# A change to a kernel

A Trainium2 kernel in raw Bass. Each change is traced through the code before it is run; then its result is given, and at the end why.

## The inputs

From the reference program:

~~~python
kernel_name = 'mk_conv_preact_d4_conv_nhwc768_r4_536b5c'
~~~

The reference program's inputs, by name, type and shape:

~~~text
x: float32 [1, 16, 16, 192]
L0_conv_qkv_w: float32 [192, 576]
L0_conv_qkv_b: float32 [576]
L0_conv_proj_w: float32 [192, 192]
L0_conv_proj_b: float32 [192]
L0_conv_rel_pos_h: float32 [31, 16]
L0_conv_rel_pos_w: float32 [31, 16]
L1_conv_wq: float32 [192, 192]
L1_conv_bq: float32 [192]
L1_conv_wk: float32 [192, 192]
L1_conv_bk: float32 [192]
L1_conv_wv: float32 [192, 192]
L1_conv_bv: float32 [192]
L1_conv_wo: float32 [192, 192]
L1_conv_bo: float32 [192]
L1_conv_attn_biases: float32 [12, 2]
L1_conv_ln1_g: float32 [192]
L1_conv_ln1_b: float32 [192]
L1_conv_ln3_g: float32 [192]
L1_conv_ln3_b: float32 [192]
L1_conv_w1: float32 [192, 768]
L1_conv_b1: float32 [768]
L1_conv_w2: float32 [768, 192]
L1_conv_b2: float32 [192]
L2_conv_registers: float32 [16, 192]
L2_conv_qkv_w: float32 [576, 192]
L2_conv_qkv_b: float32 [576]
L2_conv_out_w: float32 [192, 192]
L2_conv_out_b: float32 [192]
L3_conv_qkv_w: float32 [576, 192]
L3_conv_qkv_b: float32 [576]
L3_conv_proj_w: float32 [192, 192]
L3_conv_proj_b: float32 [192]
L3_conv_rel_pos_h: float32 [63, 16]
L3_conv_rel_pos_w: float32 [63, 16]
~~~

## The kernel

This version passes the check below. Parts that the changes do not touch are left out, as marked.

~~~python
from contextlib import ExitStack
import numpy as np
import concourse.bass as bass
from concourse import mybir
from concourse.alu_op_type import AluOpType as ALU
ACT = mybir.ActivationFunctionType
AX = mybir.AxisListType
F32 = mybir.dt.float32
F32R = mybir.dt.float32r
BF16 = mybir.dt.bfloat16
SIDE = 16
T = SIDE * SIDE
C = 192
CC = 96
NC = C // CC
HD = 16
NH = C // HD
HPC = CC // HD
P = 128
NG = 3
GH = 4
NPR = 6
DMA_WARM = (16, 24, 18, 22)
AHEAD = 7
NREG = 16
FF = 768
FM = FF // P
KEY0 = NREG
REG1 = KEY0 + T
KW = REG1 + 32
WINDOW = NREG + (SIDE // 2 + 3) * SIDE
GN_GROUP = C // 32
GN_EPS = 1e-5
LN_EPS = 1e-5
NREL = 2 * SIDE - 1
QK_SCALE = HD ** -0.5
MASKED = -2.0 ** 100
LAYERS = 4
REL_LAYERS = (0, 3)
TERMS = ((0, 0), (0, 1), (1, 2))
Q2 = NG * P
VEC = {name: 2 * n for n, name in enumerate(
    [f"bk{l}" for l in range(LAYERS)] + ["bkp"]
    + [f"{v}{l}" for l in range(LAYERS) for v in ("bq", "bo")] + ["bqp", "ln1g", "ln1b", "ln3g", "ln3b", "b2"])}
SCALED = ("w0", "w2", "w1", "wp", "w3")
def build(nc, a, out):
    with ExitStack() as ctx:
        def sb(name, shape, dt=F32):
            return ctx.enter_context(nc.sbuf_tensor(name, shape, dt))
        def key_column(l):
            return Q2 if l in REL_LAYERS else C
        def ps(name, shape):
            return ctx.enter_context(nc.psum_tensor(name, shape, F32))
        X = sb("X", [CC, NC, T])
        XN = sb("XN", [CC, NC, T])
        FL = sb("FL", [CC, NC, T])
        DV = sb("DV", [CC, NC, T])
        SQ = sb("SQ", [CC, NC, T])
        EPS = sb("EPS", [P, 1])
        VE = sb("VE", [CC, T])
        Y0 = sb("Y0", [CC, T])
        YN = sb("YN", [CC, T])
        QF = sb("QF", [CC, NC, T])
        KF = sb("KF", [CC, NC, T])
        QH = sb("QH", [CC, NC, T], F32R)
        QL = sb("QL", [CC, NC, T], F32R)
        KH = sb("KH", [CC, NC, T], F32R)
        KL = sb("KL", [CC, NC, T], F32R)
        QD = sb("QD", [P, NG, T])
        QHL = sb("QHL", [P, NG, T], F32R)
        QB = sb("QB", [P, 2, NG, T], BF16)
        QC = sb("QC", [P, 2 * NG, SIDE, SIDE], BF16)
        QR = sb("QR", [P, NG, T])
        Q1 = sb("Q1", [64, NG, T], BF16)
        RF = [sb(f"RF{i}", [CC, NC, T]) for i in range(2)]
        RH = sb("RH", [P, NG, T], F32R)
        RL = sb("RL", [P, NG, T], F32R)
        QS = [sb(f"QS{i}", [P, NH, T], F32R) for i in range(2)]
        KS = sb("KS", [P, NH, KW], F32R)
        VX = sb("VX", [P, 2, NH, 32])
        VR = sb("VR", [P, NH, 32])
        PR = sb("PR", [P, NPR, 2 * T])
        PG = [sb(f"PG{i}", [P, T]) for i in range(2)]
        NM = [sb(f"NM{i}", [P, 2, P], F32R) for i in range(2)]
        MT = [sb(f"MT{i}", [P, T], F32R) for i in range(2)]
        U = [sb(f"U{i}", [P, T]) for i in range(2)]
        LD = [sb(f"LD{i}", [P, T]) for i in range(2)]
        RD = [sb(f"RD{i}", [P, T]) for i in range(2)]
        O = [sb(f"O{i}", [P, T]) for i in range(NG)]
        STAT = sb("STAT", [CC, NC, 6])
        MS = sb("MS", [CC, NC, 2])
        GM = sb("GM", [CC, NC, 2])
        GT = sb("GT", [CC, 6, NC])
        WQKV = [sb(f"WQKV{l}", [CC, NC, key_column(l) + 2 * C]) for l in range(LAYERS)]
        WP = sb("WP", [CC, NC, 2 * C])
        WO = [sb(f"WO{l}", [P, NG, C]) for l in range(LAYERS)]
        VB = sb("VB", [P, LAYERS, C])
# ... lines 98 to 100 left out
        VECS = sb("VECS", [CC, 2 * len(VEC)])
        QBIAS = sb("QBIAS", [P, len(REL_LAYERS), NG])
        RELT = sb("RELT", [P, 4, GH * 32])
        RELB = sb("RELB", [P, 3, 4, GH * 32], BF16)
        ROPE = sb("ROPE", [CC, 2, T])
        GAVG = sb("GAVG", [CC, CC])
        ONESC = sb("ONESC", [CC, CC])
        HOT = sb("HOT", [P, T])
        MASK = sb("MASK", [P, T])
        BSEL = sb("BSEL", [P, P])
        PCOL = sb("PCOL", [P, 3])
        ABT = sb("ABT", [P, 2, NH])
        ABH = sb("ABH", [P, 2, NH], F32R)
        ABL = sb("ABL", [P, 2, NH])
        ABS = sb("ABS", [P, 3, NH])
        REGT = sb("REGT", [CC, NC, P])
        KRF = sb("KRF", [CC, NC, NREG])
        KRH = sb("KRH", [CC, NC, NREG], F32R)
        KRL = sb("KRL", [CC, NC, NREG], F32R)
        VRB = sb("VRB", [P, C])
        WARM = sb("WARM", [P, 512], BF16)
        IDF = sb("IDF", [P, P])
        IDR = sb("IDR", [P, P], F32R)
        SELM = sb("SELM", [P, GH, P], F32R)
        SELR = sb("SELR", [P, GH, 32])
        RINGS = [[ps(f"RING{r}{i}", [P, 512]) for i in range(2)] for r in range(2)]
        PA = ps("PA", [P, 512])
        PB = ps("PB", [P, 512])
        PC = [ps(f"PC{i}", [P, 512]) for i in range(2)]
        def hidden(m):
            return PR[:, m // 2, m % 2 * T:(m % 2 + 1) * T]
        RING_OF = {"v": 0, "kr": 0, "vr": 0, "m": 0, "q": 1, "r": 1, "e": 1, "f": 1}
        def ring_order(l):
            found = [("v", l, 0)] + ([("kr", 0, 0), ("vr", 0, 0)] if l == 0 else [])
            found += [("m", l, h) for h in range(NH)]
            found += [("q", l, 0)] if l in REL_LAYERS else []
            for h in range(NH):
                if l == 2 and h % GH == 0:
                    found.append(("r", l, h // GH))
                found.append(("e", l, h))
            if l == 1:
                found += [("f", l, m) for m in range(FM // 2)]
            return found
        def readers(kind, l, i):
            return {"v": [("v", 2)], "m": [("max", i + 1)], "e": [("probs", i + 1)], "r": [("reg probs", i + 1)],
                    "f": [("hid", 2 * i + 2)], "kr": [("kr f", NC)], "q": [("qf", NG)], "vr": [("vr", 1)]}[kind]
        uses = [[], []]
        for l in range(LAYERS):
            for use in ring_order(l):
                uses[RING_OF[use[0]]].append(use)
        number = {use: n for ring in uses for n, use in enumerate(ring)}
        def rel_psum(w, b):
            if w == 0:
                return PC[b][0:64, 0:NG * P].rearrange("p (r g c) -> p g r c", r=SIDE // 2, g=NG)
            return PC[b][64:128, 0:NG * P].rearrange("p (c g r) -> p g r c", c=SIDE // 2, g=NG)
        def q_psum(l, g):
            return PA[:, g * T:(g + 1) * T] if g < 2 else slot("q", l, 0)[:, 0:T]
        def rel_part(tile, w, b):
            if w == 0:
                return tile[0:64, :, :].rearrange("p g (b r c) -> p b g r c", b=2, r=SIDE // 2)[:, b]
            return tile[64:128, :, :].rearrange("p g (r b c) -> p b g r c", r=SIDE, b=2)[:, b]
        def slot(*use):
            return RINGS[RING_OF[use[0]]][number[use] % 2]
# ... lines 164 to 174 left out
                  "ab rows", "mask rows", "k scaled", "rel b0", "rel r", "rel b1", "rel b2", "idr", "sels",
                  "stored", "hid psum", "hid", "ff psum"]
        signals = {name: {l: count for l in range(LAYERS)} for name, count in {
            "channel stats": NC, "channel means": NC, "stats": 2, "gstats": 1, "ve": 1, "y0": 1, "xn": 2, "k psum": 1, "v psum": 1, "k stack": 3 * 16, "max psum": NH, "max": NH, "v": 2, "mt psum": NG, "mt": NG,
            "scores": NH, "probs": NH, "pv": NH, "u": NG, "d psum": NG, "rd": NG, "o": NG, "y psum": 1}.items()}
        signals |= {name: {l: 1 if l == 1 else NC for l in range(LAYERS)} for name in ("kh", "kl")}
        signals |= {"q psum": {0: NG, 1: 1, 2: 1, 3: NG}, "q plain": {1: 1}, "k plain": {1: 1}, "qf": {0: NG, 1: 1, 2: 0, 3: NG},
                    "qh": {0: 1, 1: 1, 2: NC, 3: 1}, "ql": {0: 1, 1: 1, 2: NC, 3: 1},
                    "q stack": {0: 2 * 16, 1: 3 * 16, 2: 3 * 16, 3: 2 * 16}}
        signals |= {"kf": {1: 1}}
        signals |= {"x": {l: 3 * NC if l == 1 else NC for l in range(LAYERS)}}
        signals |= {name: {l: count for l in REL_LAYERS} for name, count in {
            "q b0": 2, "q r": 1, "q b1": 1, "q1": 1, "q b2": 1, "q cols": 2, "rel psum": 4, "rel h": 4, "rel l": 4,
            "rel stack": 2 * 16}.items()}
        signals |= {name: {t: count for t in (1, 3)} for name, count in {
            "ln mean": 1, "dev": 2, "sq": 2, "ln var psum": 1, "ln ve": 1, "ln ln": 1, "ln y0": 1, "ln t": 2, "ni": 2}.items()}
# ... lines 191 to 193 left out
        sems = {name: ctx.enter_context(nc.semaphore(name.replace(" ", "_"))) for name in names}
        def sem(name):
            return sems[name]
        def upto(name, l, count):
            return sems[name], sum(c for k, c in signals[name].items() if k < l) + count
        def loaded(eng, *what):
            for name in what:
                eng.wait_ge(sem(f"{name} loaded"), 16)
        def vec(name, i):
            return VECS[:, VEC[name] + i:VEC[name] + i + 1]
# ... lines 204 to 206 left out
            def load(wanted):
                for name, tile, src in wanted:
                    dst = tile[:, :, :] if len(tile.shape) == 3 else tile[:, :]
                    sync.dma_start(dst, a[src]).then_inc(sem(f"{name} loaded"), 16)
            load(loads)
            for l in range(LAYERS):
                def move(signal, stack, src, done):
                    sync.wait_ge(*upto(signal, l, signals[signal][l]))
                    sync.dma_start(stack.bitcast(F32), src.bitcast(F32)).then_inc(sem(done), 16)
# ... lines 216 to 257 left out
            def scale_keys(name, w, first=C):
                loaded(pool, name)
                g.tensor_scalar(w[:, :, first:first + C], w[:, :, first:first + C], QK_SCALE, None, ALU.mult)\
                    .then_inc(sem("k scaled"), 1)
                pool.wait_ge(sem("k scaled"), 2 + SCALED.index(name))
# ... lines 263 to 291 left out
        def _(act):
            n = [0]
            def link(ins):
                n[0] += 1
                ins.then_inc(sem("act chain"), 1)
                act.wait_ge(sem("act chain"), n[0])
            A = nc.scalar.activation
            def rel_parts():
                loaded(act, "relt")
                A(RELB[:, 0], RELT[:, :, :], ACT.Copy).then_inc(sem("rel b0"), 1)
                A(RELB[0:64, 2], RELT[0:64, :, :], ACT.Copy).then_inc(sem("rel b0"), 1)
                act.wait_ge(sem("rel r"), 1)
                A(RELB[:, 1], RELT[:, :, :], ACT.Copy).then_inc(sem("rel b1"), 1)
            def rsqrt_gn(l):
                act.wait_ge(*upto("ve", l, 1))
                link(A(GT[:, 1, :], GT[:, 0, :], ACT.Ln))
                A(GT[:, 2, :], GT[:, 1, :], ACT.Exp, scale=-0.5).then_inc(sem("y0"), 1)
            def layer_norm(t):
# ... lines 310 to 312 left out
                act.wait_ge(*upto("ln var psum", t, 1))
                A(Y0[:, :], PB[0:CC, 0:T], ACT.Ln, bias=EPS[0:CC, :]).then_inc(sem("ln ln"), 1)
                act.wait_ge(*upto("ln ln", t, 1))
                A(Y0[:, :], Y0[:, :], ACT.Exp, scale=-0.5).then_inc(sem("ln y0"), 1)
                g, b = ("ln1g", "ln1b") if t == 1 else ("ln3g", "ln3b")
                for i in range(NC):
                    act.wait_ge(*upto("ln t", t, i + 1))
                    A(XN[:, i, :], SQ[:, i, :], ACT.Identity, bias=vec(b, i), scale=vec(g, i))\
                        .then_inc(sem("ni"), 1)
            def queries_keys(l):
                if l == 1:
                    act.wait_ge(*upto("qf", 1, 1))
                    A(QH[:, :, :], QF[:, :, :], ACT.Copy).then_inc(sem("qh"), 1)
                if l == 2:
                    act.wait_ge(*upto("q psum", l, 1))
                    for i in range(NC):
                        A(QH[:, i, :], PA[0:CC, i * T:(i + 1) * T], ACT.Identity, bias=vec("bq2", i))\
                            .then_inc(sem("qh"), 1)
                if l in REL_LAYERS:
                    if l == 0:
                        loaded(act, "qbias")
                    for g in range(NG):
                        act.wait_ge(*upto("q psum", l, max(g + 1, 2)))
                        A(QD[:, g, :], q_psum(l, g), ACT.Identity, bias=QBIAS[:, REL_LAYERS.index(l), g:g + 1])\
                            .then_inc(sem("qf"), 1)
                    act.wait_ge(*upto("qf", l, NG))
                    A(QB[:, 0], QD[:, :, :], ACT.Copy).then_inc(sem("q b0"), 1)
                    A(QB[64:128, 1], QD[64:128, :, :], ACT.Copy).then_inc(sem("q b0"), 1)
                if l != 1:
                    act.wait_ge(*upto("k psum", l, 1))
                    for i in range(NC):
                        A(KH[:, i, :], PB[0:CC, i * T:(i + 1) * T], ACT.Identity, bias=vec(f"bk{l}", i))\
                            .then_inc(sem("kh"), 1)
                if l in REL_LAYERS:
                    act.wait_ge(*upto("q r", l, 1))
                    A(QB[64:128, 0], QR[64:128, :, :], ACT.Copy).then_inc(sem("q b1"), 1)
                    act.wait_ge(*upto("q b1", l, 1))
                    A(cols(0), rows(0), ACT.Copy).then_inc(sem("q cols"), 1)
                    act.wait_ge(*upto("q b2", l, 1))
                    A(cols(1), rows(1), ACT.Copy).then_inc(sem("q cols"), 1)
                    for w in range(2):
                        for b in range(2):
                            act.wait_ge(*upto("rel psum", l, 2 * w + b + 1))
                            A(rel_part(RH, w, b), rel_psum(w, b), ACT.Copy).then_inc(sem("rel h"), 1)
            def cols(pair):
                return QC[:, pair * NG:(pair + 1) * NG, :, :]
            def rows(pair):
                return QB[:, pair].rearrange("p g (r c) -> p g c r", r=SIDE)
            def maxima(l, g):
                act.wait_ge(*upto("mt psum", l, g + 1))
                if g >= 2:
                    act.wait_ge(*upto("scores", l, GH * (g - 1)))
                A(MT[g % 2][:, :], PA[:, 0:T], ACT.Copy).then_inc(sem("mt"), 1)
            def probs(l, h):
                act.wait_ge(*upto("scores", l, h + 1))
                if h >= NPR:
                    act.wait_ge(*upto("pv", l, h - NPR + 1))
                A(PR[:, h % NPR, :], slot("e", l, h)[:, :], ACT.Exp).then_inc(sem("probs"), 1)
            def reg_probs(l, g):
                act.wait_ge(*upto("reg psum", l, g + 1))
                if g >= 2:
                    act.wait_ge(*upto("pv", l, GH * (g - 1)))
                A(PG[g % 2][:, :], slot("r", l, g)[:, 0:T], ACT.Exp).then_inc(sem("reg probs"), 1)
            def recip(l, g):
                act.wait_ge(*upto("d psum", l, g + 1))
                if g >= 2:
                    act.wait_ge(*upto("o", l, g - 1))
                link(A(LD[g % 2][:, :], PC[g % 2][:, T:2 * T], ACT.Ln))
                A(RD[g % 2][:, :], LD[g % 2][:, :], ACT.Exp, scale=-1.0).then_inc(sem("rd"), 1)
# ... lines 382 to 414 left out
                            .then_inc(sem("hid"), 1)
                    act.preload_act_table_set("natural_log_exp_and_others")
        @block.vector
        def _(dve):
            n = [0]
            def link(ins):
                n[0] += 1
                ins.then_inc(sem("dve chain"), 1)
                dve.wait_ge(sem("dve chain"), n[0])
            V = nc.vector
            def selectors():
                dve.wait_ge(sem("ident"), 1)
                V.tensor_copy(IDR[:, :], IDF[:, :]).then_inc(sem("idr"), 1)
                V.tensor_copy(SELM[:, :, :], IDF[:, 0:GH, None].to_broadcast([P, GH, P])).then_inc(sem("sels"), 1)
            def reg_selector():
                dve.wait_ge(sem("backgrounds"), 1)
                V.tensor_copy(SELR[:, :, 0:NREG], IDF[:, 0:GH, None].to_broadcast([P, GH, NREG]))\
                    .then_inc(sem("sels"), 1)
            def rel_parts():
                dve.wait_ge(sem("rel b0"), 2)
                V.tensor_tensor(RELT[:, :, :], RELT[:, :, :], RELB[:, 0], ALU.subtract).then_inc(sem("rel r"), 1)
                dve.wait_ge(sem("rel b1"), 1)
                V.tensor_tensor(RELB[64:128, 2], RELT[64:128, :, :], RELB[64:128, 1], ALU.subtract)\
                    .then_inc(sem("rel b2"), 1)
            def bias_cols():
                loaded(dve, "abt", "pcol")
                r = slice(64, 128)
                link(V.tensor_copy(ABH[r], ABT[r]))
                link(V.tensor_tensor(ABL[r], ABT[r], ABH[r].bitcast(F32), ALU.subtract))
                link(V.tensor_scalar(ABS[r, 0:2], ABH[r].bitcast(F32), PCOL[r, 0:1], None, ALU.mult))
                link(V.scalar_tensor_tensor(out=ABS[r, 0:2], in0=ABL[r], scalar=PCOL[r, 1:2], in1=ABS[r, 0:2],
                                            op0=ALU.mult, op1=ALU.add))
                V.tensor_tensor(ABS[r, 2], ABS[r, 0], ABS[r, 1], ALU.subtract).then_inc(sem("ab cols"), 1)
            def group_norm(l, dst):
                for i in range(NC):
                    if l:
                        dve.wait_ge(*upto("x", l - 1, signals["x"][l - 1] - NC + i + 1))
                    V.bn_stats(STAT[:, i, :], X[:, i, :]).then_inc(sem("channel stats"), 1)
                for i in range(NC):
                    dve.wait_ge(*upto("channel stats", l, i + 1))
                    V.bn_aggr(MS[:, i, :], STAT[:, i, :]).then_inc(sem("channel means"), 1)
                for i in range(NC):
                    dve.wait_ge(*upto("channel means", l, i + 1))
                    V.scalar_tensor_tensor(out=MS[:, i, 1:2], in0=MS[:, i, 0:1], scalar=MS[:, i, 0:1],
                                           in1=MS[:, i, 1:2], op0=ALU.mult, op1=ALU.add)\
                        .then_inc(sem("stats"), 1)
                dve.wait_ge(*upto("gstats", l, 1))
                link(V.tensor_copy(GM[:, :, :], PA[0:CC, 0:2 * NC].rearrange("p (i s) -> p i s", i=NC)))
                link(V.tensor_tensor(GT[:, 3, :], GM[:, :, 0], GM[:, :, 0], ALU.mult))
                V.scalar_tensor_tensor(out=GT[:, 0, :], in0=GM[:, :, 1], scalar=GN_EPS, in1=GT[:, 3, :],
                                       op0=ALU.add, op1=ALU.subtract).then_inc(sem("ve"), 1)
                dve.wait_ge(*upto("y0", l, 1))
                link(V.tensor_tensor(GT[:, 3, :], GT[:, 2, :], GT[:, 2, :], ALU.mult))
                link(V.scalar_tensor_tensor(out=GT[:, 4, :], in0=GT[:, 3, :], scalar=-0.5, in1=GT[:, 0, :],
                                            op0=ALU.mult, op1=ALU.mult))
                link(V.scalar_tensor_tensor(out=GT[:, 5, :], in0=GT[:, 4, :], scalar=1.5, in1=GT[:, 2, :],
                                            op0=ALU.add, op1=ALU.mult))
                for i in range(NC):
                    V.tensor_scalar(dst[:, i, :], X[:, i, :], GM[:, i, 0:1], GT[:, 5, i:i + 1],
                                    ALU.subtract, ALU.mult).then_inc(sem("xn"), 1)
            def layer_norm(t):
                dve.wait_ge(*upto("ln mean", t, 1))
# ... lines 477 to 479 left out
                dve.wait_ge(*upto("ln ln", t, 1))
                V.tensor_scalar(VE[:, :], PB[0:CC, 0:T], LN_EPS, None, ALU.add).then_inc(sem("ln ve"), 1)
                dve.wait_ge(*upto("ln ve", t, 1))
                dve.wait_ge(*upto("ln y0", t, 1))
                link(V.tensor_tensor(YN[:, :], Y0[:, :], Y0[:, :], ALU.mult))
                link(V.scalar_tensor_tensor(out=YN[:, :], in0=YN[:, :], scalar=-0.5, in1=VE[:, :],
# ... lines 486 to 490 left out
            def hi_lo(src, hi, lo, src_ready, hi_signal, hi_ready, lo_signal):
                dve.wait_ge(*src_ready)
                V.tensor_copy(hi, src).then_inc(sem(hi_signal), 1)
                dve.wait_ge(*hi_ready)
                V.tensor_tensor(lo, src, hi.bitcast(F32), ALU.subtract).then_inc(sem(lo_signal), 1)
            def turned(part, psum, bias, ready):
                dve.wait_ge(*ready)
                for i in range(NC):
                    V.scalar_tensor_tensor(out=RF[part][:, i, :], in0=psum[0:CC, i * T:(i + 1) * T],
                                           scalar=vec(bias, i), in1=ROPE[:, part, :], op0=ALU.add, op1=ALU.mult)\
                        .then_inc(sem("dve chain"), 1)
                    n[0] += 1
            def rotated(dst, done):
                dve.wait_ge(sem("dve chain"), n[0])
                V.tensor_tensor(dst[:, :, :], RF[0][:, :, :], RF[1][:, :, :], ALU.add).then_inc(sem(done), 1)
            def queries_keys(l):
                def low_part(lo, psum, hi, bias, ready, done):
                    dve.wait_ge(*upto(ready, l, NC))
                    for i in range(NC):
                        V.scalar_tensor_tensor(out=lo[:, i, :], in0=psum[0:CC, i * T:(i + 1) * T],
                                               scalar=vec(bias, i), in1=hi[:, i, :].bitcast(F32), op0=ALU.add,
                                               op1=ALU.subtract).then_inc(sem(done), 1)
                if l == 1:
                    loaded(dve, "rope")
                    turned(0, PA, "bq1", upto("q plain", 1, 1))
                    turned(1, PC[0], "bqp", upto("q psum", 1, 1))
                    rotated(QF, "qf")
                    dve.wait_ge(*upto("qf", 1, 1))
                    turned(0, PB, "bk1", upto("k plain", 1, 1))
                    dve.wait_ge(*upto("qh", 1, 1))
                    V.tensor_tensor(QL[:, :, :], QF[:, :, :], QH[:, :, :].bitcast(F32), ALU.subtract)\
                        .then_inc(sem("ql"), 1)
                    turned(1, PC[1], "bkp", upto("k psum", 1, 1))
                    rotated(KF, "kf")
                    hi_lo(KF[:, :, :], KH[:, :, :], KL[:, :, :], upto("kf", 1, 1), "kh", upto("kh", 1, 1), "kl")
                else:
                    if l == 2:
                        low_part(QL, PA, QH, "bq2", "qh", "ql")
                    else:
                        dve.wait_ge(*upto("qf", l, NG))
                        V.tensor_copy(QHL[:, :, :], QD[:, :, :]).then_inc(sem("qh"), 1)
                        dve.wait_ge(*upto("q b0", l, 2))
                        V.tensor_tensor(QR[:, :, :], QD[:, :, :], QB[:, 0], ALU.subtract).then_inc(sem("q r"), 1)
                        dve.wait_ge(*upto("q r", l, 1))
                        V.tensor_copy(Q1[:, :, :], QR[0:64, :, :]).then_inc(sem("q1"), 1)
                        dve.wait_ge(*upto("q1", l, 1))
                        V.tensor_tensor(QB[0:64, 1], QR[0:64, :, :], Q1[:, :, :], ALU.subtract)\
                            .then_inc(sem("q b2"), 1)
                        V.tensor_tensor(QHL[64:128, :, :], QD[64:128, :, :], QHL[64:128, :, :].bitcast(F32),
                                        ALU.subtract).then_inc(sem("ql"), 1)
                    low_part(KL, PB, KH, f"bk{l}", "kh", "kl")
                dve.wait_ge(*upto("v psum", l, 1))
                if l == 0:
                    dve.wait_ge(sem("backgrounds"), 2)
                    loaded(dve, "vb")
                for c in range(2):
                    V.tensor_tensor(VX[:, c, :, 0:HD],
                                    slot("v", l, 0)[:, c * C:(c + 1) * C].rearrange("p (h d) -> p h d", h=NH),
                                    VB[:, l, :].rearrange("p (h d) -> p h d", h=NH), ALU.add)\
                        .then_inc(sem("v"), 1)
                if l in REL_LAYERS:
                    for w in range(2):
                        for b in range(2):
                            dve.wait_ge(*upto("rel h", l, 2 * w + b + 1))
                            V.tensor_tensor(rel_part(RL, w, b), rel_psum(w, b), rel_part(RH, w, b).bitcast(F32),
                                            ALU.subtract).then_inc(sem("rel l"), 1)
            def maximum(l, h):
                g = h // GH
                if g >= 2 and h % GH == 0:
                    dve.wait_ge(*upto("mt psum", l, g - 1))
                dve.wait_ge(*upto("max psum", l, h + 1))
                n_keys = WINDOW if l == 2 else T
                V.tensor_reduce(NM[g % 2][:, :, h % GH],
                                slot("m", l, h)[:, 0:2 * n_keys].rearrange("p (q k) -> p q k", q=2),
                                AX.X, ALU.max, negate=True).then_inc(sem("max"), 1)
            def unnormalised(l, g):
                dve.wait_ge(*upto("pv", l, GH * (g + 1)))
                if g >= 2:
                    dve.wait_ge(*upto("o", l, g - 1))
                V.tensor_copy(U[g % 2][:, :], PC[g % 2][:, 0:T]).then_inc(sem("u"), 1)
            def normalised(l, g):
                dve.wait_ge(*upto("rd", l, g + 1))
                link(V.scalar_tensor_tensor(out=LD[g % 2][:, :], in0=PC[g % 2][:, T:2 * T], scalar=-1.0,
                                            in1=RD[g % 2][:, :], op0=ALU.mult, op1=ALU.mult))
                link(V.scalar_tensor_tensor(out=LD[g % 2][:, :], in0=LD[g % 2][:, :], scalar=2.0,
                                            in1=RD[g % 2][:, :], op0=ALU.add, op1=ALU.mult))
                V.tensor_tensor(O[g][:, :], LD[g % 2][:, :], U[g % 2][:, :], ALU.mult).then_inc(sem("o"), 1)
# ... lines 578 to 581 left out
                V.tensor_tensor(VRB[:, :], slot("vr", 0, 0)[:, 0:C], VB[:, 2, :], ALU.add).then_inc(sem("vr"), 1)
                dve.wait_ge(sem("vr"), 1)
# ... lines 584 to 589 left out
                                    ALU.mult).then_inc(sem("vr"), 1)
                    V.tensor_copy(VR[q, j:NH:GH, HD:32], PCOL[q, 2:3, None].to_broadcast([32, NG, HD]))\
                        .then_inc(sem("vr"), 1)
# ... lines 593 to 634 left out
        def _(pe):
            M = nc.tensor.matmul
            def keep_warm(bank, n):
                for _ in range(n):
                    M(bank, WARM[:, 0:P], WARM[:, :], start=True, stop=True)
            def take(*use):
                if number[use] >= 2:
                    former = uses[RING_OF[use[0]]][number[use] - 2]
                    for name, count in readers(*former):
                        pe.wait_ge(*upto(name, former[1], count))
                return slot(*use)
            def project(psum, w, c0, src, ready, n_ready):
                for m in range(NC):
                    for k in range(NC):
                        pe.wait_ge(ready, n_ready)
                        ins = M(psum[0:CC, m * T:(m + 1) * T], w[:, k, c0 + m * CC:c0 + (m + 1) * CC], src[:, k, :],
                                start=(k == 0), stop=(k == NC - 1))
                return ins
            def relative(l):
                pe.wait_ge(sem("rel b1"), 1)
                pe.wait_ge(sem("rel b2"), 1)
                pe.wait_ge(*upto("q b1", l, 1))
                pe.wait_ge(*upto("q b2", l, 1))
                for w in range(2):
                    if w == 1:
                        pe.wait_ge(*upto("q cols", l, 2))
                    table = 2 * REL_LAYERS.index(l) + w
                    for i in range(SIDE):
                        out = PC[i // 8][64 * w:64 * w + 64, i % 8 * NG * SIDE:(i % 8 + 1) * NG * SIDE]
                        for t, (qp, tp) in enumerate(TERMS):
                            lhsT = RELB[:, tp, table, (SIDE - 1 - i) * GH:(NREL - i) * GH]
                            q = QB[:, qp, :, i * SIDE:(i + 1) * SIDE] if w == 0 else QC[:, qp * NG:(qp + 1) * NG, i, :]
                            ins = M(out.rearrange("p (g c) -> p g c", g=NG), lhsT, q, start=(t == 0),
                                    stop=(t == len(TERMS) - 1))
                        if i % 8 == 7:
                            ins.then_inc(sem("rel psum"), 1)
            def for_maxima(l, h):
                s = take("m", l, h)
                for q in range(2):
                    if l == 2:
                        keys = slice(0, WINDOW) if q == 0 else slice(REG1 + NREG - WINDOW, REG1 + NREG)
                    else:
                        keys = slice(KEY0, REG1)
                    n_keys = keys.stop - keys.start
                    ins = M(s[:, q * n_keys:(q + 1) * n_keys], QS[l % 2][:, h, q * P:(q + 1) * P], KS[:, h, keys],
                            start=True, stop=True)
                ins.then_inc(sem("max psum"), 1)
            def turn_maxima(l, g):
                pe.wait_ge(*upto("max", l, GH * (g + 1)))
                if g == 0:
                    pe.wait_ge(sem("idr"), 1)
                    pe.wait_ge(sem("sels"), 1)
                else:
                    pe.wait_ge(*upto("mt", l, g))
                for q in range(2):
                    ins = M(PA[:, q * P:(q + 1) * P], NM[g % 2][:, q, :], IDR[:, :], start=True, stop=True)
                ins.then_inc(sem("mt psum"), 1)
            def reg_scores(l, g):
                s = take("r", l, g)
                pe.wait_ge(sem("sels"), 2)
                pe.wait_ge(*upto("mt", l, g + 1))
                for j in range(GH):
                    dst = s[32 * j:32 * j + 32, 0:T]
                    M(dst, KS[:, GH * g + j, REG1:KW].bitcast(F32), QS[l % 2][:, GH * g + j, :].bitcast(F32),
                      start=True, stop=False)
                    ins = M(dst, SELR[:, j, :], MT[g % 2][:, :].bitcast(F32), start=False, stop=True)
                ins.then_inc(sem("reg psum"), 1)
            def scores(l, h):
                s = take("e", l, h)
                pe.wait_ge(*upto("mt", l, h // GH + 1))
                for k in range(2):
                    dst = s[:, k * T:(k + 1) * T]
                    M(dst, KS[:, h, KEY0 + k * P:KEY0 + (k + 1) * P], QS[l % 2][:, h, :], start=True, stop=False)
                    ins = M(dst, SELM[:, h % GH, :], MT[h // GH % 2][:, :], start=False, stop=True)
                ins.then_inc(sem("scores"), 1)
# ... lines 710 to 715 left out
                        pe.wait_ge(sem("vr"), 1 + 2 * GH)
# ... lines 717 to 727 left out
            def row_sums(l, g):
                if l == 0 and g == 0:
                    loaded(pe, "bsel")
                pe.wait_ge(*upto("u", l, g + 1))
                M(PC[g % 2][:, T:2 * T], BSEL[:, :], U[g % 2][:, :], start=True, stop=True)\
                    .then_inc(sem("d psum"), 1)
            def out_project(l, g):
                if g == 0:
                    loaded(pe, f"wo{l}")
                pe.wait_ge(*upto("o", l, g + 1))
                for m in range(NC):
                    ins = M(PB[0:CC, m * T:(m + 1) * T], WO[l][:, g, m * CC:(m + 1) * CC], O[g][:, :],
                            start=(g == 0 and m == 0), stop=(g == NG - 1), skip_group_check=True)
                if g == NG - 1:
                    ins.then_inc(sem("y psum"), 1)
# ... lines 743 to 756 left out
            def layer_norm(t, free, ready, n_ready):
                pe.wait_ge(ready, n_ready)
                for k in range(NC):
                    ins = M(PA[0:CC, 0:T], ONESC[:, :], FL[:, k, :], start=(k == 0), stop=(k == NC - 1))
                ins.then_inc(sem("ln mean"), 1)
                keep_warm(free, 4)
                for k in range(NC):
                    pe.wait_ge(*upto("sq", t, k + 1))
                    ins = M(PB[0:CC, 0:T], ONESC[:, :], SQ[:, k, :], start=(k == 0), stop=(k == NC - 1))
                ins.then_inc(sem("ln var psum"), 1)
                keep_warm(free, 18)
            def take_free(l):
                pe.wait_ge(*upto("probs", l, NH - 1))
                return slot("e", l, NH - 2)[:, :]
            pe.wait_ge(sem("warm"), 1)
            for l in range(LAYERS):
# ... lines 773 to 778 left out
                    .then_inc(sem("gstats"), 1)
# ... lines 780 to 786 left out
                if l in REL_LAYERS:
                    for g in range(NG):
                        dst = q_psum(l, g) if g < 2 else take("q", l, 0)[:, 0:T]
                        for k in range(NC):
                            pe.wait_ge(*ready)
                            ins = M(dst, WQKV[l][:, k, g * P:(g + 1) * P], XN[:, k, :], start=(k == 0),
                                    stop=(k == NC - 1))
                        ins.then_inc(sem("q psum"), 1)
                else:
                    last = project(PA, WQKV[l], 0, XN, *ready)
                    if l == 1:
                        last.then_inc(sem("q plain"), 1)
                        loaded(pe, "wp")
                        last = project(PC[0], WP, 0, XN, *ready)
                    last.then_inc(sem("q psum"), 1)
                pe.wait_ge(sem("k scaled"), 2 + SCALED.index("wp" if l == 1 else f"w{l}"))
                last = project(PB, WQKV[l], key_column(l), XN, *ready)
                if l == 1:
                    last.then_inc(sem("k plain"), 1)
                    last = project(PC[1], WP, C, XN, *ready)
                last.then_inc(sem("k psum"), 1)
                s = take("v", l, 0)
                for c in range(2):
# ... lines 810 to 874 left out
                        pe.wait_ge(sem("hid"), c + 1)
# ... lines 876 to 879 left out
def layouts(inp):
# ... lines 881 to 884 left out
    def qk_order(l, w):
        q = w[..., np.tile(order2, (1, 2)).reshape(Q2)] if l in REL_LAYERS else w[..., order]
        return np.concatenate([q, w[..., C + order], w[..., 2 * C:]], -1)
    def chunks(w):
        return np.ascontiguousarray(w.reshape(NC, CC, -1).transpose(1, 0, 2))
    def column(v):
        return v.reshape(NC, CC).T
    def by_quadrant(w):
        padded = np.zeros((NG, GH, 32, C), f32)
        padded[:, :, :HD] = w.reshape(NG, GH, HD, C)
        return np.ascontiguousarray(padded.transpose(1, 2, 0, 3).reshape(P, NG, C))
    def swapped(w):
        return w.reshape(*w.shape[:-1], NH, 2, HD // 2)[..., ::-1, :].reshape(w.shape)
    def toeplitz(rel):
        t = np.zeros((2, HD, GH, 32, GH), f32)
        for j in range(GH):
            t[:, :, j, :NREL, j] = rel[:NREL][::-1].T
        return t.reshape(P, GH * 32)
    L = {k: np.asarray(v) for k, v in inp.items()}
# ... lines 904 to 935 left out
    group = np.arange(CC) // GN_GROUP
# ... lines 937 to 959 left out
def kernel(**inputs):
    import concourse.bacc as bacc
    from concourse.bass_utils import run_bass_kernel_spmd
    nc = bacc.Bacc("TRN2", target_bir_lowering=False, num_devices=1)
    arrays = layouts(inputs)
    args = {name: nc.dram_tensor(f"in_{name}", v.shape, F32, kind="ExternalInput").ap() for name, v in arrays.items()}
    out = nc.dram_tensor("out_xT", (CC, NC, T), F32, kind="ExternalOutput").ap()
    build(nc, args, out)
    r = run_bass_kernel_spmd(nc, [{f"in_{name}": v for name, v in arrays.items()}], core_ids=[0])
    got = r.results[0]["out_xT"]
    return got.transpose(2, 1, 0).reshape(1, SIDE, SIDE, C)
~~~

## The check

Each version is built for the chip and then run in the instruction-level simulator with its race detector on. The run must end, and the outputs must be finite and agree with the reference within bounds. A version can fail by a data race, a semaphore race, a deadlock, NaN or inf, wrong values, a read of memory that it has not written, or a refusal by the build. The simulator fills memory that was never written with NaN and refuses most reads of bytes that still belong to an earlier tile.

## Change 1, to the kernel above

~~~diff
--- before.py
+++ after.py
@@ -143,7 +143,7 @@
             return found
         def readers(kind, l, i):
             return {"v": [("v", 2)], "m": [("max", i + 1)], "e": [("probs", i + 1)], "r": [("reg probs", i + 1)],
-                    "f": [("hid", 2 * i + 2)], "kr": [("kr f", NC)], "q": [("qf", NG)], "vr": [("vr", 1)]}[kind]
+                    "f": [("hid", 2 * i + 2)], "kr": [("kr f", NC)], "q": [("qf", NG), ("q b0", NG)], "vr": [("vr", 1)]}[kind]
         uses = [[], []]
         for l in range(LAYERS):
             for use in ring_order(l):
@@ -155,6 +155,11 @@
             return PC[b][64:128, 0:NG * P].rearrange("p (c g r) -> p g r c", c=SIDE // 2, g=NG)
         def q_psum(l, g):
             return PA[:, g * T:(g + 1) * T] if g < 2 else slot("q", l, 0)[:, 0:T]
+        def chunk_psum(part, l, i):
+            bank = PA if part == "q" else PB
+            if l == 2 and i:
+                return PC[part == "k"][0:CC, 0:T]
+            return bank[0:CC, i * T:(i + 1) * T]
         def rel_part(tile, w, b):
             if w == 0:
                 return tile[0:64, :, :].rearrange("p g (b r c) -> p b g r c", b=2, r=SIDE // 2)[:, b]
@@ -175,16 +180,16 @@
                   "ab rows", "mask rows", "k scaled", "rel b0", "rel r", "rel b1", "rel b2", "idr", "sels",
                   "stored", "hid psum", "hid", "ff psum"]
         signals = {name: {l: count for l in range(LAYERS)} for name, count in {
-            "channel stats": NC, "channel means": NC, "stats": 2, "gstats": 1, "ve": 1, "y0": 1, "xn": 2, "k psum": 1, "v psum": 1, "k stack": 3 * 16, "max psum": NH, "max": NH, "v": 2, "mt psum": NG, "mt": NG,
+            "channel stats": NC, "channel means": NC, "stats": 2, "gstats": 1, "ve": 1, "gm": 1, "y0": 1, "xn": 2, "v psum": 1, "k stack": 3 * 16, "max psum": NH, "max": NH, "v": 2, "mt psum": NG, "mt": NG,
             "scores": NH, "probs": NH, "pv": NH, "u": NG, "d psum": NG, "rd": NG, "o": NG, "y psum": 1}.items()}
         signals |= {name: {l: 1 if l == 1 else NC for l in range(LAYERS)} for name in ("kh", "kl")}
-        signals |= {"q psum": {0: NG, 1: 1, 2: 1, 3: NG}, "q plain": {1: 1}, "k plain": {1: 1}, "qf": {0: NG, 1: 1, 2: 0, 3: NG},
+        signals |= {"q psum": {0: NG, 1: 1, 2: NC, 3: NG}, "k psum": {0: 1, 1: 1, 2: NC, 3: 1}, "q plain": {1: 1}, "k plain": {1: 1}, "qf": {0: NG, 1: 1, 2: 0, 3: NG},
                     "qh": {0: 1, 1: 1, 2: NC, 3: 1}, "ql": {0: 1, 1: 1, 2: NC, 3: 1},
                     "q stack": {0: 2 * 16, 1: 3 * 16, 2: 3 * 16, 3: 2 * 16}}
         signals |= {"kf": {1: 1}}
         signals |= {"x": {l: 3 * NC if l == 1 else NC for l in range(LAYERS)}}
         signals |= {name: {l: count for l in REL_LAYERS} for name, count in {
-            "q b0": 2, "q r": 1, "q b1": 1, "q1": 1, "q b2": 1, "q cols": 2, "rel psum": 4, "rel h": 4, "rel l": 4,
+            "q b0": NG + 1, "q r": 1, "q b1": 1, "q1": 1, "q b2": 1, "q cols": 2, "rel psum": 4, "rel h": 4, "rel l": 4,
             "rel stack": 2 * 16}.items()}
         signals |= {name: {t: count for t in (1, 3)} for name, count in {
             "ln mean": 1, "dev": 2, "sq": 2, "ln var psum": 1, "ln ve": 1, "ln ln": 1, "ln y0": 1, "ln t": 2, "ni": 2}.items()}
@@ -319,30 +324,30 @@
                     act.wait_ge(*upto("ln t", t, i + 1))
                     A(XN[:, i, :], SQ[:, i, :], ACT.Identity, bias=vec(b, i), scale=vec(g, i))\
                         .then_inc(sem("ni"), 1)
+            def k_high(l):
+                for i in range(NC):
+                    act.wait_ge(*upto("k psum", l, i + 1 if l == 2 else 1))
+                    A(KH[:, i, :], chunk_psum("k", l, i), ACT.Identity, bias=vec(f"bk{l}", i)).then_inc(sem("kh"), 1)
             def queries_keys(l):
                 if l == 1:
                     act.wait_ge(*upto("qf", 1, 1))
                     A(QH[:, :, :], QF[:, :, :], ACT.Copy).then_inc(sem("qh"), 1)
                 if l == 2:
-                    act.wait_ge(*upto("q psum", l, 1))
                     for i in range(NC):
-                        A(QH[:, i, :], PA[0:CC, i * T:(i + 1) * T], ACT.Identity, bias=vec("bq2", i))\
+                        act.wait_ge(*upto("q psum", l, i + 1))
+                        A(QH[:, i, :], chunk_psum("q", l, i), ACT.Identity, bias=vec("bq2", i))\
                             .then_inc(sem("qh"), 1)
                 if l in REL_LAYERS:
                     if l == 0:
                         loaded(act, "qbias")
                     for g in range(NG):
                         act.wait_ge(*upto("q psum", l, max(g + 1, 2)))
-                        A(QD[:, g, :], q_psum(l, g), ACT.Identity, bias=QBIAS[:, REL_LAYERS.index(l), g:g + 1])\
-                            .then_inc(sem("qf"), 1)
+                        A(QB[:, 0, g, :], q_psum(l, g), ACT.Identity, bias=QBIAS[:, REL_LAYERS.index(l), g:g + 1])\
+                            .then_inc(sem("q b0"), 1)
                     act.wait_ge(*upto("qf", l, NG))
-                    A(QB[:, 0], QD[:, :, :], ACT.Copy).then_inc(sem("q b0"), 1)
                     A(QB[64:128, 1], QD[64:128, :, :], ACT.Copy).then_inc(sem("q b0"), 1)
-                if l != 1:
-                    act.wait_ge(*upto("k psum", l, 1))
-                    for i in range(NC):
-                        A(KH[:, i, :], PB[0:CC, i * T:(i + 1) * T], ACT.Identity, bias=vec(f"bk{l}", i))\
-                            .then_inc(sem("kh"), 1)
+                if l == 2:
+                    k_high(l)
                 if l in REL_LAYERS:
                     act.wait_ge(*upto("q r", l, 1))
                     A(QB[64:128, 0], QR[64:128, :, :], ACT.Copy).then_inc(sem("q b1"), 1)
@@ -350,6 +355,7 @@
                     A(cols(0), rows(0), ACT.Copy).then_inc(sem("q cols"), 1)
                     act.wait_ge(*upto("q b2", l, 1))
                     A(cols(1), rows(1), ACT.Copy).then_inc(sem("q cols"), 1)
+                    k_high(l)
                     for w in range(2):
                         for b in range(2):
                             act.wait_ge(*upto("rel psum", l, 2 * w + b + 1))
@@ -459,16 +465,22 @@
                                            in1=MS[:, i, 1:2], op0=ALU.mult, op1=ALU.add)\
                         .then_inc(sem("stats"), 1)
                 dve.wait_ge(*upto("gstats", l, 1))
-                link(V.tensor_copy(GM[:, :, :], PA[0:CC, 0:2 * NC].rearrange("p (i s) -> p i s", i=NC)))
-                link(V.tensor_tensor(GT[:, 3, :], GM[:, :, 0], GM[:, :, 0], ALU.mult))
-                V.scalar_tensor_tensor(out=GT[:, 0, :], in0=GM[:, :, 1], scalar=GN_EPS, in1=GT[:, 3, :],
+                group = PA[0:CC, 0:2 * NC].rearrange("p (i s) -> p i s", i=NC)
+                for i in range(NC):
+                    n[0] += 1
+                    V.tensor_scalar(GT[:, 3, i:i + 1], group[:, i, 0:1], group[:, i, 0:1], None, ALU.mult)\
+                        .then_inc(sem("dve chain"), 1)
+                dve.wait_ge(sem("dve chain"), n[0])
+                V.scalar_tensor_tensor(out=GT[:, 0, :], in0=group[:, :, 1], scalar=GN_EPS, in1=GT[:, 3, :],
                                        op0=ALU.add, op1=ALU.subtract).then_inc(sem("ve"), 1)
+                V.tensor_copy(GM[:, :, :], group).then_inc(sem("gm"), 1)
                 dve.wait_ge(*upto("y0", l, 1))
                 link(V.tensor_tensor(GT[:, 3, :], GT[:, 2, :], GT[:, 2, :], ALU.mult))
                 link(V.scalar_tensor_tensor(out=GT[:, 4, :], in0=GT[:, 3, :], scalar=-0.5, in1=GT[:, 0, :],
                                             op0=ALU.mult, op1=ALU.mult))
                 link(V.scalar_tensor_tensor(out=GT[:, 5, :], in0=GT[:, 4, :], scalar=1.5, in1=GT[:, 2, :],
                                             op0=ALU.add, op1=ALU.mult))
+                dve.wait_ge(*upto("gm", l, 1))
                 for i in range(NC):
                     V.tensor_scalar(dst[:, i, :], X[:, i, :], GM[:, i, 0:1], GT[:, 5, i:i + 1],
                                     ALU.subtract, ALU.mult).then_inc(sem("xn"), 1)
@@ -504,10 +516,10 @@
                 dve.wait_ge(sem("dve chain"), n[0])
                 V.tensor_tensor(dst[:, :, :], RF[0][:, :, :], RF[1][:, :, :], ALU.add).then_inc(sem(done), 1)
             def queries_keys(l):
-                def low_part(lo, psum, hi, bias, ready, done):
-                    dve.wait_ge(*upto(ready, l, NC))
+                def low_part(lo, part, hi, bias, ready, done):
                     for i in range(NC):
-                        V.scalar_tensor_tensor(out=lo[:, i, :], in0=psum[0:CC, i * T:(i + 1) * T],
+                        dve.wait_ge(*upto(ready, l, i + 1))
+                        V.scalar_tensor_tensor(out=lo[:, i, :], in0=chunk_psum(part, l, i),
                                                scalar=vec(bias, i), in1=hi[:, i, :].bitcast(F32), op0=ALU.add,
                                                op1=ALU.subtract).then_inc(sem(done), 1)
                 if l == 1:
@@ -525,20 +537,33 @@
                     hi_lo(KF[:, :, :], KH[:, :, :], KL[:, :, :], upto("kf", 1, 1), "kh", upto("kh", 1, 1), "kl")
                 else:
                     if l == 2:
-                        low_part(QL, PA, QH, "bq2", "qh", "ql")
+                        low_part(QL, "q", QH, "bq2", "qh", "ql")
                     else:
+                        if l == 0:
+                            loaded(dve, "qbias")
+                        for g in range(NG):
+                            dve.wait_ge(*upto("q psum", l, max(g + 1, 2)))
+                            V.tensor_scalar(QD[:, g, :], q_psum(l, g), QBIAS[:, REL_LAYERS.index(l), g:g + 1], None,
+                                            ALU.add).then_inc(sem("qf"), 1)
                         dve.wait_ge(*upto("qf", l, NG))
-                        V.tensor_copy(QHL[:, :, :], QD[:, :, :]).then_inc(sem("qh"), 1)
-                        dve.wait_ge(*upto("q b0", l, 2))
+                        dve.wait_ge(*upto("q b0", l, NG))
                         V.tensor_tensor(QR[:, :, :], QD[:, :, :], QB[:, 0], ALU.subtract).then_inc(sem("q r"), 1)
                         dve.wait_ge(*upto("q r", l, 1))
                         V.tensor_copy(Q1[:, :, :], QR[0:64, :, :]).then_inc(sem("q1"), 1)
                         dve.wait_ge(*upto("q1", l, 1))
                         V.tensor_tensor(QB[0:64, 1], QR[0:64, :, :], Q1[:, :, :], ALU.subtract)\
                             .then_inc(sem("q b2"), 1)
+                        V.tensor_copy(QHL[:, :, :], QD[:, :, :]).then_inc(sem("qh"), 1)
+                        dve.wait_ge(*upto("qh", l, 1))
                         V.tensor_tensor(QHL[64:128, :, :], QD[64:128, :, :], QHL[64:128, :, :].bitcast(F32),
                                         ALU.subtract).then_inc(sem("ql"), 1)
-                    low_part(KL, PB, KH, f"bk{l}", "kh", "kl")
+                    low_part(KL, "k", KH, f"bk{l}", "kh", "kl")
+                if l in REL_LAYERS:
+                    for w in range(2):
+                        for b in range(2):
+                            dve.wait_ge(*upto("rel h", l, 2 * w + b + 1))
+                            V.tensor_tensor(rel_part(RL, w, b), rel_psum(w, b), rel_part(RH, w, b).bitcast(F32),
+                                            ALU.subtract).then_inc(sem("rel l"), 1)
                 dve.wait_ge(*upto("v psum", l, 1))
                 if l == 0:
                     dve.wait_ge(sem("backgrounds"), 2)
@@ -548,12 +573,6 @@
                                     slot("v", l, 0)[:, c * C:(c + 1) * C].rearrange("p (h d) -> p h d", h=NH),
                                     VB[:, l, :].rearrange("p (h d) -> p h d", h=NH), ALU.add)\
                         .then_inc(sem("v"), 1)
-                if l in REL_LAYERS:
-                    for w in range(2):
-                        for b in range(2):
-                            dve.wait_ge(*upto("rel h", l, 2 * w + b + 1))
-                            V.tensor_tensor(rel_part(RL, w, b), rel_psum(w, b), rel_part(RH, w, b).bitcast(F32),
-                                            ALU.subtract).then_inc(sem("rel l"), 1)
             def maximum(l, h):
                 g = h // GH
                 if g >= 2 and h % GH == 0:
@@ -643,16 +662,21 @@
                     for name, count in readers(*former):
                         pe.wait_ge(*upto(name, former[1], count))
                 return slot(*use)
-            def project(psum, w, c0, src, ready, n_ready):
+            def chunk_ready(ready, n_ready, k):
+                pe.wait_ge(ready, n_ready - NC + k + 1)
+            def project(chunk, w, c0, src, ready, n_ready, done=None):
                 for m in range(NC):
                     for k in range(NC):
-                        pe.wait_ge(ready, n_ready)
-                        ins = M(psum[0:CC, m * T:(m + 1) * T], w[:, k, c0 + m * CC:c0 + (m + 1) * CC], src[:, k, :],
+                        chunk_ready(ready, n_ready, k)
+                        ins = M(chunk(m), w[:, k, c0 + m * CC:c0 + (m + 1) * CC], src[:, k, :],
                                 start=(k == 0), stop=(k == NC - 1))
+                    if m < NC - 1 and done:
+                        ins.then_inc(sem(done), 1)
                 return ins
             def relative(l):
                 pe.wait_ge(sem("rel b1"), 1)
                 pe.wait_ge(sem("rel b2"), 1)
+                pe.wait_ge(*upto("q b0", l, NG + 1))
                 pe.wait_ge(*upto("q b1", l, 1))
                 pe.wait_ge(*upto("q b2", l, 1))
                 for w in range(2):
@@ -788,22 +812,23 @@
                     for g in range(NG):
                         dst = q_psum(l, g) if g < 2 else take("q", l, 0)[:, 0:T]
                         for k in range(NC):
-                            pe.wait_ge(*ready)
+                            chunk_ready(*ready, k)
                             ins = M(dst, WQKV[l][:, k, g * P:(g + 1) * P], XN[:, k, :], start=(k == 0),
                                     stop=(k == NC - 1))
                         ins.then_inc(sem("q psum"), 1)
                 else:
-                    last = project(PA, WQKV[l], 0, XN, *ready)
+                    last = project(lambda m: chunk_psum("q", l, m), WQKV[l], 0, XN, *ready, "q psum" if l == 2 else None)
                     if l == 1:
                         last.then_inc(sem("q plain"), 1)
                         loaded(pe, "wp")
-                        last = project(PC[0], WP, 0, XN, *ready)
+                        last = project(lambda m: PC[0][0:CC, m * T:(m + 1) * T], WP, 0, XN, *ready)
                     last.then_inc(sem("q psum"), 1)
                 pe.wait_ge(sem("k scaled"), 2 + SCALED.index("wp" if l == 1 else f"w{l}"))
-                last = project(PB, WQKV[l], key_column(l), XN, *ready)
+                last = project(lambda m: chunk_psum("k", l, m), WQKV[l], key_column(l), XN, *ready,
+                               "k psum" if l == 2 else None)
                 if l == 1:
                     last.then_inc(sem("k plain"), 1)
-                    last = project(PC[1], WP, C, XN, *ready)
+                    last = project(lambda m: PC[1][0:CC, m * T:(m + 1) * T], WP, C, XN, *ready)
                 last.then_inc(sem("k psum"), 1)
                 s = take("v", l, 0)
                 for c in range(2):
~~~

### Trace

1. Hunks in order.
- `readers`: `"q"` gains `("q b0", NG)`.
- `chunk_psum`: chunks sit in `PA`/`PB`; layer 2 chunk 1 moves to `PC[0]` (q) or `PC[1]` (k).
- `signals`: new `"gm"`; `q psum` and `k psum` count `NC` in layer 2; `q b0` counts `NG + 1`.
- ScalarE: new `k_high`; per-chunk `QH`; `QB[:, 0, g, :]` is read straight from `q_psum(l, g)`, incrementing `q b0`; `k_high(l)` moves after the `cols` copies in layers 0 and 3.
- VectorE `group_norm`: squares are taken from `PA` directly; the `GM` copy moves later, with `gm`.
- VectorE `low_part`: waits per chunk on `upto(ready, l, i + 1)`.
- VectorE, layers 0 and 3: writes `QD` from `q_psum(l, g)`, increments `qf`; the `QHL` copy moves; the `rel l` block moves before the `v` block.
- TensorE: `chunk_ready`, `project` with `done`, and a `q b0` wait in `relative`.

2. Does `sem("gm")` exist? `sems` is built from `names`, partly written in lines 164 to 174 and possibly extended in lines 191 to 193, which are left out. The diff does not touch the printed tail of that list. The verdict does not rest on it.

3. Counts. `q psum` layer 2: `project` increments at m=0 through `done`, and `last.then_inc` adds one, giving 2 = `NC`. `k psum` is the same. `q b0`: three from the loop plus the `QB[64:128, 1]` copy give 4 = `NG + 1`. `qf` in layers 0 and 3: three from VectorE. `qh` there stays 1. `kh` gets 2 from `k_high` in layers 0, 2 and 3. All totals match the table.

4. Operands in `group_norm`. `tensor_scalar(GT[:, 3, i:i + 1], group[:, i, 0:1], group[:, i, 0:1], None, ALU.mult)` has one PSUM tensor input and one PSUM pointer scalar. The Trainium skill, "PSUM — Partial Sum Buffer", allows VectorE one PSUM tensor input and says pointer scalars do not count. The following `scalar_tensor_tensor` takes `group[:, :, 1]` from PSUM and `GT[:, 3, :]` from SBUF, which is legal. The `dve chain` wait on `n[0]` orders it after both squares. `GM` is read only after `wait_ge(*upto("gm", l, 1))`. TensorE overwrites `PA` after `ready`; the `xn` increments follow the `gm` wait, and the definition of `ready` is left out.

5. `chunk_ready`: with `n_ready` = base + 2, k=0 waits base + 1 and k=1 waits base + 2. `xn` and `ni` are incremented once per chunk i, by one engine, and matmul k reads `XN[:, k, :]`. Each read has its producer's count.

6. Who reads the query banks in layer 0? `PA` is `[P, 512]` fp32, 2 KiB per partition, one bank. TensorE writes g=0 to `PA[:, 0:256]`, g=1 to `PA[:, 256:512]`, g=2 to the ring slot, and `q psum` reaches 1, 2, 3.
- ScalarE: g=0 waits `q psum` ≥ 2 and reads `PA[:, 0:256]`; g=1 waits ≥ 2 and reads `PA[:, 256:512]`; g=2 waits ≥ 3 and reads `slot("q", 0, 0)[:, 0:256]`.
- VectorE: the same three waits, `upto("q psum", l, max(g + 1, 2))`, and the same three operands through `q_psum(l, g)`.
Both engines cover partitions 0 to 127, so all four quadrants. The wait for 2 keeps both away from TensorE's writes to `PA`.

7. Is anything between the two readers? VectorE's loop waits only on `q psum` and `qbias loaded`. Its first wait on ScalarE is `upto("q b0", l, NG)`, placed after the loop. ScalarE's first wait on VectorE is `upto("qf", l, NG)`, also after its loop. Before the change only ScalarE read these banks. Now one increment, `q psum` reaching 2, releases both engines onto `PA`, and the value 3 releases both onto the ring slot. The same skill page states that two engines on one bank × quadrant raise `PSUM_COLLISION`, a ScalarE read with a VectorE read included, at the same or disjoint columns, and that colliding readers get wrong data. The pair is unordered on every schedule, in layer 0 and again in layer 3.

8. `low_part` for keys in layer 0. `chunk_psum("k", 0, i)` gives `PB[0:96, 0:256]` and `PB[0:96, 256:512]`, one bank, since the split needs `l == 2`. ScalarE `k_high` reads chunk 0 (`kh` = 1), then chunk 1 (`kh` = 2). VectorE i=0 now waits `kh` ≥ 1 and reads `PB` while ScalarE's chunk 1 read may be running. The removed `upto(ready, l, NC)` wait was what kept them apart. This is a second unordered ScalarE/VectorE pair, in quadrants 0 to 2 of `PB`, later than the one in step 7.

9. Layer 2. Chunk 0 is in `PA` or `PB` and chunk 1 in `PC[0]` or `PC[1]`. ScalarE reads chunk 0 at `q psum` base + 1 while TensorE writes `PC[0]`, a different bank. VectorE reads chunk i after `qh` counts i + 1, when ScalarE has finished that bank. The earlier readers of `PC` are `recip` and `normalised` of layer 1; the chain from `o` through `y psum` and `x` to `xn` passes partly through lines left out.

10. Deadlock in layer 0? ScalarE: `q b0` 1 to 3, `qf` wait, `q b0` 4, `q r`, `q b1`, `q b2`, `k_high`, `rel psum`. VectorE: `qf` 1 to 3, `q b0` ≥ 3, `q r`, `q1`, `q b2`, `qh`, `kh`, `rel h`, `v psum`. TensorE issues q, k, then `take("v", ...)`; `relative` needs `q b0` 4, `q b1`, `q b2`, `q cols`, all produced before VectorE's `kh` wait or ScalarE's `k_high`. The call site of `relative` is left out; the printed lines form no cycle.

11. SBUF ordering. ScalarE overwrites `QB[64:128, 0]` after `q r`, which the VectorE read of `QB[:, 0]` increments. The in-place `QHL[64:128]` subtraction now waits on `qh`. `cols(1)` reads `QB[:, 1]`, whose upper half ScalarE wrote as `q b0` 4; ScalarE waits on `q b1`, a later instruction of its own queue, and not on `q b0` 4 itself. The old VectorE wait `upto("q b0", l, 2)` covered it by way of `q r`. This is at most a further possible race, met after step 7.

12. Values. `QB[:, 0]` is bf16 of psum + bias and `QD` is fp32 of the same sum, so `QR` remains the residual.

13. Weighing. The fault in step 7 is certain: ScalarE and VectorE read `PA` in layer 0 behind the same `q psum` ≥ 2 wait with no order between them. The `PB` pair in step 8 follows, and step 11 is only possible. The `gm` name depends on omitted lines. The forecast is a PSUM bank conflict reported as a data race at the first query evacuation of layer 0.

Verdict before the run: it fails with a data race (chance of passing: 7 in 100).

### Result

The version failed with a data race.

~~~text
PsumBankConflict: PSUM bank conflict (core 0): Activation READ(PA) and the earlier DVE READ(PA) both use PSUM bank 4, partitions 0-31, and nothing orders them: the earlier instruction is DVE instruction #21 and engine Activation is only synchronized with DVE instructions through #18.
Prior Instruction I-594 : DVE TensorScalarPtr wait:S[q_psum]>=2 out=[dt.float32@QD_set+256:[[768, 128], [1, 256]]] in=[dt.float32@PA_set+256:[[512, 128], [1, 256]], dt.float32@QBIAS_set+1:[[6, 128], [1, 1]]] op0=AluOpType.add reverse0=False op1=AluOpType.bypass reverse1=False apply_transpose=False is_tensor_scalar_addr=False is_scalar_tensor_tensor=False is_tensor_tensor_scan=False negate_second_output=False  update:S[qf]++1
Current Instruction I-230 : ACT Activation wait:S[q_psum]>=2 out=[dt.bfloat16@QB_set:[[1536, 128], [1, 256]]] in=[dt.float32@PA_set:[[512, 128], [1, 256]], dt.float32@QBIAS_set:[[6, 128], [1, 1]], 1, 0] func=ActivationFunctionType.Identity  update:S[q_b0]++1
~~~

## Trying a fix

Step 7 found it: I-230 (Activation) and I-594 (DVE #21) both wait `q_psum` >= 2 and read `PA`, bank 4, with DVE ordered only through #18. ScalarE must follow `qf`, per bank. Steps 8 and 11 name a like pair on `PB` and an indirect wait, mended too.

~~~diff
--- before.py
+++ after.py
@@ -343,4 +343,5 @@
                     for g in range(NG):
                         act.wait_ge(*upto("q psum", l, max(g + 1, 2)))
+                        act.wait_ge(*upto("qf", l, max(g + 1, 2)))
                         A(QB[:, 0, g, :], q_psum(l, g), ACT.Identity, bias=QBIAS[:, REL_LAYERS.index(l), g:g + 1])\
                             .then_inc(sem("q b0"), 1)
@@ -354,4 +355,5 @@
                     act.wait_ge(*upto("q b1", l, 1))
                     A(cols(0), rows(0), ACT.Copy).then_inc(sem("q cols"), 1)
+                    act.wait_ge(*upto("q b0", l, NG + 1))
                     act.wait_ge(*upto("q b2", l, 1))
                     A(cols(1), rows(1), ACT.Copy).then_inc(sem("q cols"), 1)
@@ -519,5 +521,5 @@
                 def low_part(lo, part, hi, bias, ready, done):
                     for i in range(NC):
-                        dve.wait_ge(*upto(ready, l, i + 1))
+                        dve.wait_ge(*upto(ready, l, i + 1 if l == 2 else NC))
                         V.scalar_tensor_tensor(out=lo[:, i, :], in0=chunk_psum(part, l, i),
                                                scalar=vec(bias, i), in1=hi[:, i, :].bitcast(F32), op0=ALU.add,
~~~

ScalarE now reads `PA` after both VectorE reads of it, and the ring slot after `qf` counts 3. In `low_part`, VectorE reads `PB` after both `kh` increments, except in layer 2, where the chunks have separate banks. VectorE's `qf` loop waits on nothing from ScalarE, so no cycle arises there. The main risk is a hidden deadlock: `v` now follows `rel l`, and the call site of `relative` is left out. A pass is likely. Chance of passing: 80 in 100.

The patched version passed the check.

The patched version passed, though it was not run on a chip. The patch cures the query fault: ScalarE reads each query bank after VectorE's reads there. It gives up the overlap on `PA` and the ring slot, and per-chunk `KL` work in layers 0 and 3. The rule needs an order between the two engines, not this one: making VectorE wait for ScalarE's `q b0` counts, per bank, would also serve. No run tested the `PB` hunk or the added `q b0` wait alone. The printed code leaves the `PB` reads unordered, as step 8 says, so the same rule asks for an order there; the need for the `q b0` wait is not proven. The deadlock risk at the left-out call of `relative` did not arise.

## Why change 1 failed

The rule is stated in the Trainium skill, "PSUM — Partial Sum Buffer": two engines may not access one bank × quadrant at once, reads included. In the original kernel ScalarE alone read `q_psum`, and VectorE worked from `QD` in SBUF.

A run on a chip would go wrong when the reads overlap (not run): that page reports `PSUM_COLLISION`, status 1004, and mostly wrong read data.

The trace in hindsight. Step 7 decided it, on the operands listed in step 6. Step 7's "only ScalarE read these banks" is false as written: VectorE already read `PA` in `group_norm`, `turned` and `low_part`. It holds for the `q_psum` reads. Step 9's list of earlier `PC` readers is incomplete: in layer 1 `unnormalised` and `turned` read `PC` too.

The `gm` doubt of step 2 is settled, since the version built and ran. The `PB` pair of step 8 was not reached in the failing run; the patched version removes it. The patched version also gives ScalarE a direct wait for the step 11 write. Steps 2, 4, 5, 9 and 10 rested partly on left-out lines.

To carry over. When a change splits a PSUM evacuation between ScalarE and VectorE, or loosens a wait to per-chunk counts, map each operand to its bank and quadrant and find the semaphore between the two readers. A shared wait on the producer orders neither reader against the other, and disjoint columns of one bank do not help.
